# A change to a kernel

A Trainium2 kernel in raw Bass for eight cores. Each change is traced through the code before it is run; then its result is given, and at the end why.

## The inputs

From the reference program:

~~~python
kernel_name = 'mk_flamingo_gated_d4_seqx_r8_32a6c6'
~~~

The reference program's inputs, by name, type and shape, before any split over the cores:

~~~text
x: float32 [16, 64, 512]
ctx_4096: float32 [16, 64, 512]
pos_BxS2: int32 [16, 64]
mask_BxSxS2_ik0: int32 [16, 64, 64]
g_xattn: float32 [4]
g_ffn: float32 [4]
L0_xattn_Wq: float32 [512, 4096]
L0_xattn_Wk: float32 [512, 512]
L0_xattn_Wv: float32 [512, 512]
L0_xattn_Wo: float32 [4096, 512]
L0_ffn_w_gate: float32 [256, 512]
L0_ffn_s_wgate: float32 [256]
L0_ffn_w_up: float32 [256, 512]
L0_ffn_s_wup: float32 [256]
L0_ffn_w_down: float32 [512, 256]
L0_ffn_s_wdown: float32 [512]
L0_ffn_inv_gate: float32 [512]
L0_ffn_inv_up: float32 [512]
L0_ffn_inv_inter: float32 [256]
L1_xattn_Wq: float32 [512, 4096]
L1_xattn_Wk: float32 [512, 1024]
L1_xattn_Wv: float32 [512, 1024]
L1_xattn_Wo: float32 [4096, 512]
L1_ffn_W_org: float32 [512, 512]
L1_ffn_lora_down: float32 [8, 512, 64]
L1_ffn_lora_up: float32 [8, 64, 512]
L1_ffn_lora_keys: float32 [8, 128]
L1_ffn_Wq: float32 [128, 512]
L2_xattn_Wq: float32 [1536, 512]
L2_xattn_Wk: float32 [384, 512]
L2_xattn_Wv: float32 [384, 512]
L2_xattn_Wo: float32 [512, 1536]
L2_ffn_W_base: float32 [512, 512]
L2_ffn_b_base: float32 [512]
L2_ffn_W_router: float32 [8, 512]
L2_ffn_A: float32 [8, 16, 512]
L2_ffn_B: float32 [8, 512, 16]
L3_ffn_w_gate_up: float32 [2752, 512]
L3_ffn_w_down: float32 [512, 1376]
~~~

## The kernel

This version passes the check below. Parts that the changes do not touch are left out, as marked.

~~~python
from contextlib import ExitStack
import numpy as np
import concourse.bass as bass
from concourse import mybir
CORES = 8
P = 128
B, S, D = 16, 64, 512
BC = B // CORES
KC = D // P
G = 4
BANK = 512
HIDDEN = 2.0 ** 64
FAR = -3.0e38
# ... lines 14 to 16 left out
GUESS_SCALE = ROOT_SCALE ** (1 / 3)
ROOT_GUESS = 519895977.0
I0, I3 = 256, 1376
# ... lines 20 to 25 stand in the diff
POSITIONS = 512
SUMMED_BY_DVE = (0,)
HD = (128, 128, 96)
# ... lines 29 to 35 left out
ALU, ACT, AX_X = mybir.AluOpType, mybir.ActivationFunctionType, mybir.AxisListType.X
# ... lines 37 to 43 left out
def signals(step):
    kind = step[0]
# ... lines 46 to 48 left out
        return dict(act=["hi"])
    if kind == "LO":
        return dict(dve=["lo"])
    if kind == "LN":
        root = ["half", "guess", "a", "y", "t", "q", "r"]
        return dict(dve=["z", "stats", "moments"] + root + CENTRED[step[1]] if step[1] in CENTRED else ["stats", "moments"] + root + ["z"])
    if kind == "TURN":
        return dict(pe=["turned"], act=["hi0", "hi1"], dve=["lo"])
    if kind == "SPREAD":
        return dict(act=["spread"])
    if kind == "GATES":
        return dict(act=["gates"])
    if kind == "ROPE":
        return dict(pe=["table"], dve=["table"])
    if kind == "HOT":
        return dict(dve=["pos", "neg", "wrap", "clip", "hot"])
    if kind == "MASK":
        return dict(dve=["magic", "one", "far"])
    if kind == "BLANK":
        return dict(pool=["blank"])
    if kind == "KEYS":
        return dict(pe=["made"]) if step[1] == 1 else dict(pe=["made"], act=["out"])
    if kind == "KROPE":
        return dict(dve=["cosed", "sined"], pool=["out"])
    if kind == "KTURN":
        return dict(pe=["turned"], act=["out"])
    if kind == "VALUES":
        return dict(pe=["made"], act=["out"])
    if kind == "QUERIES":
        return dict(pe=["made"]) if step[1] == 1 else dict(pe=["made"], act=["out"])
    if kind == "QROPE":
        return dict(dve=["cosed", "sined", "out"]) if step[1] in SUMMED_BY_DVE else dict(dve=["cosed", "sined"], pool=["out"])
    if kind == "QTURN":
        return dict(pe=["turned"], act=["out"]) if step[1] == 1 else dict(pe=["turned"], dve=["out"])
    if kind == "SCORES":
        return dict(pe=["made"], dve=["bias"], act=["exp"])
    if kind == "SCALE":
        return dict(dve=["inv"], pool=["p"])
    if kind == "PTURN":
        return dict(pe=["turned"], act=["out"])
    if kind == "PV":
        return dict(pe=["made"], act=["hi"], dve=["lo"])
    if kind == "WO":
        return dict(pe=["made"])
    if kind in ("OUT", "ADD1", "ADD3"):
        return dict(dve=["x"])
    if kind == "QUANT0":
        return dict(pool=["product1"], dve=["product0"] + [w + c for w in ("amax", "scale", "inverse", "q") for c in "01"])
    if kind == "QTURN0":
        return dict(pe=["turned"], act=["out"])
    if kind == "GATE0":
        return dict(pe=["made"], act=["tanh"], dve=["gate", "up", "silu", "gated", "clipped"])
    if kind == "QUANT0I":
        return dict(dve=["product", "amax", "scale", "inverse", "q"])
    if kind == "DOWN0":
        return dict(pe=["made"], dve=["scaled", "x"])
    if kind in ("LORA1", "BASE1", "BASE1LO", "UP1", "BASE2", "BASE2LO"):
        return dict(pe=["made"])
    if kind in ("MEAN1", "ROUTE1"):
        return dict(pe=["made"], dve=["out"])
    if kind == "SCORE1":
        return dict(pe=["made"], act=["exp"], dve=["max", "bias", "inv", "coef"])
    if kind == "COEF1":
        return dict(dve=["out"])
    if kind == "HTURN1":
        return dict(pe=["turned"], act=["hi"], dve=["lo"])
    if kind == "ROUTE2":
        return dict(pe=["made"], dve=["top", "where", "index", "gap", "den", "w1", "w2", "o1", "o2", "w", "hw"], act=["exp"])
    if kind == "BIAS2":
        return dict(pool=["gated", "x"])
    if kind == "HTURN2":
        return dict(pe=["turned"], act=["hi"], dve=["lo"])
# ... lines 121 to 139 stand in the diff
        return dict(pe=["turned"], act=["hi"], dve=["lo"])
    if kind == "DOWN3":
        return dict(pe=["made"])
    raise ValueError(kind)
def banks(step):
    kind = step[0]
    me = lambda bank, who, event: {bank: (who, step, event)}
# ... lines 147 to 153 left out
        bank = "q%d" % (step[2] % 2)
# ... lines 155 to 160 left out
        bank = "q%d" % (step[2] % 2)
# ... lines 162 to 188 left out
    if kind == "HTURN1":
        return me("v", "dve", "lo")
    if kind == "ROUTE2":
        return me("q0", "dve", "hw")
    if kind == "BASE2":
        return {"o": ("dve", ("ADD2",), "x")}
# ... lines 195 to 212 stand in the diff
        return me(("t", "p")[step[1] % 2], "dve", "lo")
    if kind == "DOWN3":
        return {"o": ("dve", ("ADD3",), "x")} if step[1] == 0 else {}
    return {}
def tiles_of(step):
    kind = step[0]
# ... lines 219 to 234 left out
    if kind in ("BASE1", "BASE1LO"):
# ... lines 236 to 240 left out
    if kind in ("BASE2", "BASE2LO"):
# ... lines 242 to 266 left out
FEED0 = """lo lo OUT:0 LN:f0 hi VALUES:1:1 lo hi hi KEYS:1:1 hi hi WARM:p:9:0 hi QUANT0 lo hi QTURN0:0 KROPE:0 lo
    QTURN0:1 lo GATE0 QUANT0I hi hi WARM:p:12:1 KROPE:1 KTURN:0 QTURN0:2 lo DOWN0 KTURN:1 LN:a1 TURN:a1 hi hi lo
# ... lines 269 to 277 stand in the diff
    kind, *rest = word.split(":")
    return (kind, *(int(r) if r.isdigit() else r if r == "ctx" or len(r) == 1 else (r[0], int(r[1])) for r in rest))
# ... lines 280 to 304 left out
    for step in main:
# ... lines 306 to 312 left out
    def split(queue, before=None):
# ... lines 314 to 323 left out
    for step in main:
# ... lines 325 to 336 left out
INPUTS = [("x", D, F32, 0), ("ident", P, F32, 0), ("ctx", D, F32, 1), ("gates", 16, F32, 1), ("pos", P, I32, 8),
          ("rope", POSITIONS // P * 2 * P, F32, 8), ("mask", BC * S, I32, 8), ("ffn0", 3 * D + 3 * I0, F32, 12),
          ("route1", KC * ROUTER + EXPERTS + P, F32, 26), ("bias2", D + 16, F32, 32), ("fourier", 14 * P, F32, 36)]
def build(nc, dram, y):
# ... lines 341 to 343 left out
    for step in steps:
# ... lines 345 to 349 left out
    for step in steps:
        for bank, reader in banks(step).items():
# ... lines 352 to 354 left out
    def at(who, step, event):
        return events[who, step, event]
    with ExitStack() as ctx:
        def sb(name, cols, dt=F32, stack=ctx):
            return stack.enter_context(nc.sbuf_tensor(name, [P, cols], dt))
        def sem(name):
            return ctx.enter_context(nc.semaphore(name))
        done = {e: sem(e + "_done") for e in ENGINES}
        pe_done, act_done, dve_done, pool_done = (done[e] for e in ENGINES)
        loaded = {name: sem("loaded_" + name) for name, *_ in INPUTS}
        tile_in = [sem("tile_in%d" % i) for i in range(RAW_SLOTS)]
        stored = sem("stored")
        x, ctxn, zn = sb("x_sb", D), sb("ctx_sb", D), sb("zn", D)
        zT, ctxT = sb("zT", 2 * KC * P, F32R), sb("ctxT", 2 * KC * P, F32R)
        hid = sb("hid", 2 * KC * BC * 2 * S, F32R)
        ident, gates, tg = sb("ident_sb", P), sb("gates_sb", 16), sb("tanh_gates", 8)
# ... lines 371 to 386 left out
        KT, V = sb("KT", 8 * P, F32, attn), sb("V", 8 * P, F32, attn)
        inner = ExitStack()
        QT = [sb("QT%d" % i, BC * G * S, F32, inner) for i in range(2)]
        prob = [sb("prob%d" % i, BC * (G // 2 * P + S), F32, inner) for i in range(2)]
        PT = sb("PT", G * P, F32, inner)
# ... lines 392 to 395 left out
        q0t, q0 = sb("q0t", 2 * D + I0, F32, ff0), sb("q0", 2 * D + I0, F32, ff0)
        qT0 = sb("qT0", 2 * D + I0, F32R, ff0)
        gu0, th0, in0, y0 = sb("gu0", 2 * I0, F32, ff0), sb("th0", I0, F32, ff0), sb("in0", I0, F32, ff0), sb("y0", D, F32, ff0)
        sc0 = sb("sc0", 16, F32, ff0)
        ff0.close()
        ff1 = ExitStack()
        mean1, same1 = sb("mean1", KC * P, F32, ff1), sb("same1", P, F32, ff1)
        q1, rt1 = sb("q1", P, F32, ff1), sb("rt1", 32, F32, ff1)
        h1, hT1 = sb("h1", D, F32, ff1), sb("hT1", 2 * D, F32R, ff1)
# ... lines 405 to 416 stand in the diff
        hT3 = sb("hT3", 2 * CHUNKS3 * P, F32R)
        bank = {n: ctx.enter_context(nc.psum_tensor("bank_" + n, [P, BANK], F32))
                for n in ("q0", "q1", "t", "s0", "s1", "p", "v", "o")}
        zTv, ctxTv = (t[:, :].rearrange("p (a k t) -> p a k t", a=2, k=KC) for t in (zT, ctxT))
        keys_of = hid[:, :].rearrange("p (a k b c) -> p a k b c", a=2, k=KC, b=BC)
        both_of = hid[:, :].rearrange("p (a k c) -> p a k c", a=2, k=KC)
        splitv = [w[:, :].rearrange("p (a c) -> p a c", a=2) for w in split]
        otv = [o[:, :].rearrange("p (a g b q) -> p a g b q", a=2, g=G, b=BC) for o in OT]
# ... lines 425 to 430 stand in the diff
                 "rope": rope[:, :], "mask": mraw[:, :], "ffn0": inv0[:, :], "route1": route1[:, :], "bias2": bias2[:, :],
                 "fourier": four[:, :]}
        def run(me, handlers):
# ... lines 434 to 438 left out
            def one(step, event):
                count[0] += 1
                assert events[me, step, event] == count[0], (me, step, event)
                return 1
# ... lines 443 to 445 left out
        def _(sp):
            waiting = list(INPUTS)
            offset = 0
            for i in range(len(tiles) + 1):
                while waiting and (waiting[0][3] <= i or i == len(tiles)):
# ... lines 451 to 453 left out
                    sp.dma_start(loads[name], dram[name]).then_inc(loaded[name], 16)
# ... lines 455 to 471 left out
        def _(pe):
            one = counter("pe")
            def bank_free(step, name):
                if bank_before[step, name] is not None:
                    pe.wait_ge(done[bank_before[step, name][0]], at(*bank_before[step, name]))
# ... lines 477 to 484 left out
            def three(out, lhs, rhs, first=True, last=True, lhs_hi=None, lhs_lo=None, rhs_lo=None, part=slice(3)):
# ... lines 486 to 488 left out
                for a, b, lo in passes[part]:
                    if lo is not None:
                        pe.wait_ge(dve_done, lo)
                    for i in range(len(lhs)):
                        if lhs_hi is not None and a == b == 0 and i == len(lhs) // 2:
                            pe.wait_ge(act_done, lhs_hi)
                        mm = pe.matmul(out, lhs[i][a], rhs[i][b], start=first and i == a == b == 0,
# ... lines 496 to 642 left out
            def quantized(out, c, w, w_lo, n, k0, width):
                for a in range(2):
                    if a == 1:
                        pe.wait_ge(dve_done, w_lo)
                    for k in range(n):
                        mm = pe.matmul(out, qT0[:, c * D + k * P:c * D + (k + 1) * P], w[:, a, k * D + k0:k * D + k0 + width],
                                       start=k == 0 and a == 0, stop=k == n - 1 and a == 1)
                return mm
            def gate0(step):
# ... lines 652 to 655 left out
                for c in range(2):
                    mm = quantized(bank["v"][:, c * I0:(c + 1) * I0], c, w, w_lo, KC, c * I0, I0)
# ... lines 658 to 680 left out
            def route2(step):
                from_latents(step, ("route2",), "q0", EXPERTS * RANK + EXPERTS)
            def mean1_(step):
# ... lines 684 to 686 left out
                for k in range(KC):
                    mm = pe.matmul(bank["s0"][:, k * P:(k + 1) * P], zn[:, k * P:(k + 1) * P], same1[:, :], start=True, stop=True)
                mm.then_inc(pe_done, one(step, "made"))
            def route1_(step):
                bank_free(step, "s1")
                pe.wait_ge(dve_done, at("dve", ("MEAN1",), "out"))
                for k in range(KC):
                    mm = pe.matmul(bank["s1"][:, 0:P], route1[:, k * ROUTER:(k + 1) * ROUTER], mean1[:, k * P:(k + 1) * P],
                                   start=k == 0, stop=k == KC - 1)
                mm.then_inc(pe_done, one(step, "made"))
# ... lines 697 to 701 left out
            def h_turn1(step):
                pe.wait_ge(dve_done, at("dve", ("COEF1",), "out"))
                bank_free(step, "v")
                for k in range(KC):
                    mm = pe.transpose(bank["v"][:, k * P:(k + 1) * P], h1[:, k * P:(k + 1) * P], ident[:, :])
                mm.then_inc(pe_done, one(step, "turned"))
            def up1(step):
                w = tile_split(("up1",))
                pe.wait_ge(act_done, at("act", ("HTURN1",), "hi"))
                three(bank["o"][:, :], [[hT1[:, a * D + k * P:a * D + (k + 1) * P] for a in range(2)] for k in range(KC)],
                      [[w[:, a, k * D:(k + 1) * D] for a in range(2)] for k in range(KC)], first=False,
                      lhs_lo=at("dve", ("HTURN1",), "lo")).then_inc(pe_done, one(step, "made"))
            def h_turn2(step):
                pe.wait_ge(dve_done, at("dve", ("ROUTE2",), "hw"))
                bank_free(step, "t")
                pe.transpose(bank["t"][:, 0:P], h2[:, :], ident[:, :]).then_inc(pe_done, one(step, "turned"))
            def add2(step):
                w = tile_split(("up2",))
                pe.wait_ge(act_done, at("act", ("HTURN2",), "hi"))
                three(bank["o"][:, :], [[hT2[:, a * P:(a + 1) * P] for a in range(2)]], [[w[:, a, 0:D] for a in range(2)]], first=False,
# ... lines 722 to 764 stand in the diff
                latents_in = transposed(("f", 3))
                w, w_lo = tile_hi(("gate3", m))
                o, n = GATE_BANKS[m % 3], 2 * gate_columns(m)
                bank_free(step, o)
                three(bank[o][:, 0:n], latents(), [[w[:, a, k * n:(k + 1) * n] for a in range(2)] for k in range(KC)], **latents_in, rhs_lo=w_lo
                      ).then_inc(pe_done, one(step, "made"))
            def h_turn3(step):
                m = step[1]
                pe.wait_ge(dve_done, at("dve", ("GATE3", m), "h"))
                o = ("t", "p")[m % 2]
                bank_free(step, o)
                for i in range(-(-gate_columns(m) // P)):
                    n = chunk_rows(2 * m + i)
                    mm = pe.transpose(bank[o][0:n, i * P:(i + 1) * P], h3[m % 2][:, i * P:i * P + n], ident[:, :])
                mm.then_inc(pe_done, one(step, "turned"))
            def down3(step):
                d = step[1]
                w = tile_split(("down3", d))
# ... lines 783 to 786 left out
                own = range(4 * d, min(4 * d + 4, CHUNKS3))
                hv = hT3[:, :].rearrange("p (a c t) -> p a c t", a=2, c=CHUNKS3)
                three(bank["o"][:, :], [[hv[0:chunk_rows(c), a, c, :] for a in range(2)] for c in own],
                      [[w[0:chunk_rows(c), a, (c % 4) * D:(c % 4 + 1) * D] for a in range(2)] for c in own],
                      d == 0, own[-1] == CHUNKS3 - 1,
                      lhs_lo=at("dve", last, "lo")).then_inc(pe_done, one(step, "made"))
# ... lines 793 to 800 stand in the diff
            def copy(dst, src, step, event, **scaled):
                act.activation(dst, src, ACT.Copy, **scaled).then_inc(act_done, one(step, event))
# ... lines 803 to 808 left out
            def turn(step):
                act.wait_ge(pe_done, at("pe", step, "turned"))
                for h in range(2):
                    own = slice(h * D // 2, (h + 1) * D // 2)
                    copy((ctxT if step[1] == "ctx" else zT)[:, own], bank["t"][:, own], step, "hi%d" % h)
            def spread(step):
                act.wait_ge(dve_done, at("dve", ("TURN", step[1]), "lo"))
# ... lines 816 to 821 left out
            def gate_tanh(step):
                act.wait_ge(loaded["gates"], 16)
# ... lines 824 to 847 left out
            def exp(step):
# ... lines 849 to 855 left out
                for t in range(G):
                    dst = own_keys(prob[g % 2])[:, t // (G // 2), t % (G // 2), :] if lay == 1 else prob[g % 2][:, t * P:(t + 1) * P]
                    c = (g % 2) * G + t
                    ins = act.activation(dst, bank["s%d" % (g % 2)][:, t * n:(t + 1) * n], ACT.Exp, bias=bias[:, c:c + 1], scale=-1.0,
# ... lines 860 to 894 left out
            def route1_exp(step):
                act.wait_ge(dve_done, at("dve", step, "bias"))
                act.activation(rt1[:, 8:16], bank["p"][:, 0:EXPERTS], ACT.Exp, bias=rt1[:, 1:2], scale=float(1.0 / np.sqrt(ROUTER)),
                               accum_out=rt1[:, 2:3]).then_inc(act_done, one(step, "exp"))
            def h_turn1(step):
                act.wait_ge(pe_done, at("pe", step, "turned"))
                copy(hT1[:, 0:D], bank["v"][:, :], step, "hi")
            def route2(step):
                act.wait_ge(dve_done, at("dve", step, "gap"))
                act.activation(rt2[:, 20:21], rt2[:, 19:20], ACT.Exp).then_inc(act_done, one(step, "exp"))
            def h_turn2(step):
# ... lines 906 to 926 stand in the diff
                act.wait_ge(pe_done, at("pe", step, "made"))
                if m:
                    act.wait_ge(dve_done, at("dve", ("GATE3", m - 1), "gated"))
                else:
                    act.wait_ge(dve_done, at("dve", ("LN", ("f", 3)), "tanh"))
                act.activation(th3[:, 0:n], bank[GATE_BANKS[m % 3]][:, 0:n], ACT.Tanh, scale=ln[:, 9:10]).then_inc(act_done, one(step, "tanh"))
            hv3 = hT3[:, :].rearrange("p (a c) -> p a c", a=2)
            def h_turn3(step):
                m = step[1]
                n, rows = -(-gate_columns(m) // P) * P, chunk_rows(2 * m)
                act.wait_ge(pe_done, at("pe", step, "turned"))
# ... lines 938 to 945 stand in the diff
            def then(step, event, ins):
                ins.then_inc(dve_done, one(step, event))
                dve.wait_ge(dve_done, at("dve", step, event))
            root, scaled_gate, half_root, half_square, row_sum = ln[:, 12:13], ln[:, 9:10], ln[:, 9:10], ln[:, 15:16], ln[:, 16:17]
            def gated_add(step, src, scalar):
                dve.scalar_tensor_tensor(x[:, :], src, scalar, x[:, :], ALU.mult, ALU.add, accum_out=row_sum).then_inc(dve_done, one(step, "x"))
            def split_lo(step):
                _, i, h = step
                dve.wait_ge(act_done, at("act", ("HI", i, h), "hi"))
                w = splitv[i % SPLIT_SLOTS]
# ... lines 956 to 962 stand in the diff
                    dve.wait_ge(loaded["x"], 16)
                else:
                    dve.wait_ge(dve_done, at("dve", X_FROM[tag], "x"))
                if tag in CENTRED:
                    dve.tensor_scalar(zn[:, :], x[:, :], float(D), row_sum, ALU.mult, ALU.subtract).then_inc(dve_done, one(step, "z"))
                then(step, "stats", dve.bn_stats(ln[:, 0:6], x[:, :]))
# ... lines 969 to 998 left out
            def rope_hot(step):
# ... lines 1000 to 1006 left out
                for c in range(POSITIONS // P):
                    ins = dve.tensor_scalar(hot[:, c * P:(c + 1) * P], pf, gates[:, 8 + c:9 + c], None, ALU.is_equal)
# ... lines 1009 to 1015 left out
                dve.tensor_copy(one_r[:, :], ident[:, :]).then_inc(dve_done, one(step, "one"))
# ... lines 1017 to 1107 left out
            def gate0(step):
                dve.wait_ge(pe_done, at("pe", step, "made"))
                for c, event in enumerate(("gate", "up")):
                    own = slice(c * I0, (c + 1) * I0)
# ... lines 1112 to 1129 left out
                dve.tensor_copy(mean1[:, :], bank["s0"][:, :]).then_inc(dve_done, one(step, "out"))
            def route1_(step):
                dve.wait_ge(pe_done, at("pe", step, "made"))
                dve.tensor_copy(q1[:, :], bank["s1"][:, 0:P]).then_inc(dve_done, one(step, "out"))
# ... lines 1134 to 1143 left out
                dve.tensor_tensor(per_expert(h1[:, :]), per_expert(bank["q0"][:, :]),
                                  rt1[:, 16:24].unsqueeze(2).broadcast_to([P, EXPERTS, RANK1]), ALU.mult).then_inc(dve_done, one(step, "out"))
            def h_turn1(step):
# ... lines 1147 to 1151 left out
            def route2(step):
                n, rt, b = EXPERTS * RANK, rt2, bank["q0"]
                dve.wait_ge(pe_done, at("pe", step, "made"))
                dve.wait_ge(loaded["bias2"], 16)
# ... lines 1156 to 1159 left out
                dve.wait_ge(act_done, at("act", step, "exp"))
# ... lines 1161 to 1163 left out
                for i in range(2):
                    dve.tensor_scalar(rt[:, 32 + 8 * i:40 + 8 * i], bias2[:, D:D + EXPERTS], rt[:, 16 + i:17 + i],
                                      rt[:, 22 + i:23 + i], ALU.is_equal, ALU.mult).then_inc(dve_done, one(step, "o%d" % (i + 1)))
                dve.wait_ge(dve_done, at("dve", step, "o2"))
                then(step, "w", dve.tensor_tensor(rt[:, 48:56], rt[:, 32:40], rt[:, 40:48], ALU.add))
                dve.scalar_tensor_tensor(h2[:, :].rearrange("p (e r) -> p e r", e=EXPERTS), b[:, 0:n].rearrange("p (e r) -> p e r", e=EXPERTS), 2.0,
                                         rt[:, 48:56].unsqueeze(2).broadcast_to([P, EXPERTS, RANK]), ALU.mult, ALU.mult).then_inc(dve_done, one(step, "hw"))
            def h_turn2(step):
                dve.wait_ge(act_done, at("act", step, "hi"))
                dve.tensor_tensor(hT2[:, P:2 * P], bank["t"][:, 0:P], f(hT2[:, 0:P]), ALU.subtract).then_inc(dve_done, one(step, "lo"))
            def add2(step):
                dve.wait_ge(pe_done, at("pe", step, "made"))
# ... lines 1176 to 1213 stand in the diff
                n, b = gate_columns(m), bank[GATE_BANKS[m % 3]]
                dve.wait_ge(act_done, at("act", step, "tanh"))
                if m >= 2:
                    dve.wait_ge(pe_done, at("pe", ("HTURN3", m - 2), "turned"))
                then(step, "gated", dve.scalar_tensor_tensor(t3[:, 0:n], th3[:, 0:n], 1.0, b[:, 0:n], ALU.add, ALU.mult))
                then(step, "h", dve.scalar_tensor_tensor(h3[m % 2][:, 0:n], t3[:, 0:n], half_square, b[:, n:2 * n], ALU.mult, ALU.mult))
            hv3 = hT3[:, :].rearrange("p (a c) -> p a c", a=2)
            def h_turn3(step):
# ... lines 1222 to 1224 left out
                own = slice(m * GATE3, m * GATE3 + n)
                dve.tensor_tensor(hv3[0:rows, 1, own], bank[("t", "p")[m % 2]][0:rows, 0:n], f(hv3[0:rows, 0, own]), ALU.subtract
                                  ).then_inc(dve_done, one(step, "lo"))
            def add3(step):
                dve.wait_ge(pe_done, at("pe", ("DOWN3", (CHUNKS3 - 1) // 4), "made"))
                gated_add(step, bank["o"][:, :], tg[:, 7:8])
# ... lines 1231 to 1237 stand in the diff
            one = counter("pool")
            def blank(step):
                pool.wait_ge(dve_done, at("dve", ("DOWN0",), "x"))
                for i in range(2):
                    ins = pool.memset(prob[i][:, :], 0.0)
                ins.then_inc(pool_done, one(step, "blank"))
            def rotated(step, dst, free):
# ... lines 1245 to 1247 left out
                pool.tensor_tensor(dst[:, :], turned[0][:, :], turned[1][:, :], ALU.add).then_inc(pool_done, one(step, "out"))
# ... lines 1249 to 1255 left out
            def scale_probs(step):
                _, lay, g = step
                pool.wait_ge(dve_done, at("dve", step, "inv"))
                pr = own_keys(prob[g % 2]) if lay == 1 else blocks(prob[g % 2][:, 0:G * P], P)
                inv = blocks(sinv[:, (g % 2) * G:(g % 2 + 1) * G], 1).broadcast_to(pr.shape)
                pool.tensor_tensor(pr, pr, inv, ALU.mult).then_inc(pool_done, one(step, "p"))
# ... lines 1262 to 1273 left out
def constants():
    inv = (1.0 / np.float32(10000.0) ** (np.arange(0, P, 2, dtype=np.float32) / np.float32(P))).astype(np.float32)
# ... lines 1276 to 1279 left out
    def fourier(n):
# ... lines 1281 to 1285 left out
        swap = np.concatenate([imag[:, fc], real[:, fs]], 1)
        swap[:, [0, h]] = 0.0
        wc = np.where((fc == 0) | (fc == h), 1.0, 2.0)[:, None] / n
        same = np.concatenate([wc * np.cos(a)[fc], (2.0 / n) * np.cos(a)[fs]], 0)
# ... lines 1290 to 1295 left out
    fwd, swap, same, cross = fourier(2 * S)
# ... lines 1297 to 1324 left out
        kind = name[0]
        if kind in ("q", "k", "v"):
# ... lines 1327 to 1371 left out
    for core in range(CORES):
        own = slice(core * BC, (core + 1) * BC)
        mask = a["mask_BxSxS2_ik0"][own].transpose(1, 0, 2).reshape(S, BC * S)
        cores.append(dict(every, x=a["x"][own].reshape(P, D), ctx=a["ctx_4096"][own].reshape(P, D),
                          pos=rows(a["pos_BxS2"][own].reshape(-1)), mask=np.concatenate([mask] * (P // S), 0)))
# ... lines 1377 to 1387 left out
~~~

## The check

Each version is built for the chip and then run in the instruction-level simulator with its race detector on. The run must end, and the outputs must be finite and agree with the reference within bounds. A version can fail by a data race, a semaphore race, a deadlock, NaN or inf, wrong values, a read of memory that it has not written, or a refusal by the build. The simulator fills memory that was never written with NaN and refuses most reads of bytes that still belong to an earlier tile.

## Change 1, to the kernel above

~~~diff
--- before.py
+++ after.py
@@ -20,6 +20,9 @@
 EXPERTS, RANK, RANK1, ROUTER = 8, 16, 64, 128
 GATE3 = 256
 GATE_BANKS = ("q0", "q1", "s0")
+MIX_BANKS = (("s0", "s1"), ("p", "v"))
+MIX_COLS = D // 2
+N3 = MIX_COLS // S
 TILES3 = -(-I3 // GATE3)
 CHUNKS3 = -(-I3 // P)
 CENTRED = {("a", 1): ["table"], ("f", 1): ["gate", "same"], ("f", 2): ["gate"], ("f", 3): ["tanh", "gated"]}
@@ -121,19 +124,25 @@
     if kind == "ADD2":
         return dict(pe=["made"], dve=["x"])
     if kind == "CONTEXT3":
-        return dict(pe=["k", "kswap", "v0", "v1"], act=["v0", "v1"])
+        return dict(pe=["made"], act=["out"])
+    if kind == "VALUES3":
+        return dict(pe=["made"], act=["v0", "v1"])
     if kind == "FORWARD3":
-        return dict(pe=["q"], act=["q"], dve=["same", "swap"])
+        return dict(pe=["q"], dve=["products"])
     if kind == "INVERSE3":
-        return dict(pe=["corr"], act=["corr"])
+        return dict(pe=["corr"])
+    if kind == "TOP3":
+        return dict(dve=["top", "drop", "shift"], act=["terms", "exp"])
     if kind == "LAGS3":
-        return dict(dve=["top", "shift", "rest", "weights", "sum", "inv", "w"], act=["exp"])
+        return dict(dve=["rest", "sum", "inv", "weights", "w"])
     if kind == "WTURN3":
         return dict(pe=["turned"], act=["out"])
     if kind == "MIX3":
-        return dict(pe=["w0", "s0", "w1", "s1"], dve=["w0", "s0", "w1", "s1"])
+        return dict(pe=["made"], dve=["p0", "p1"])
     if kind == "RESULT3":
-        return dict(pe=["made"], dve=["x"])
+        return dict(pe=["made"])
+    if kind == "JOIN3":
+        return dict(dve=["x"])
     if kind == "GATE3":
         return dict(pe=["made"], act=["tanh"], dve=["gated", "h"])
     if kind == "HTURN3":
@@ -195,18 +204,19 @@
     if kind == "HTURN2":
         return me("t", "dve", "lo")
     if kind == "CONTEXT3":
-        return {"s0": ("dve", ("FORWARD3",), "same"), "s1": ("dve", ("FORWARD3",), "swap"),
-                "p": ("act", step, "v0"), "v": ("act", step, "v1")}
+        return me("s%d" % step[1], "act", "out")
+    if kind == "VALUES3":
+        return {"p": ("act", step, "v0"), "v": ("act", step, "v1")}
     if kind == "FORWARD3":
-        return me("q0", "act", "q")
+        return {"q0": ("dve", ("FORWARD3", 1), "products")} if step[1] == 0 else {}
     if kind == "INVERSE3":
-        return me("q1", "act", "corr")
+        return {"q1": ("dve", ("LAGS3", 1), "rest")} if step[1] == 0 else {}
     if kind == "WTURN3":
-        return me("t", "act", "out")
+        return {"t": ("act", ("WTURN3", 1), "out")} if step[1] == 0 else {}
     if kind == "MIX3":
-        return {"q0": ("dve", step, "w0"), "q1": ("dve", step, "s0"), "s0": ("dve", step, "w1"), "s1": ("dve", step, "s1")}
+        return {MIX_BANKS[step[1]][b]: ("dve", step, "p%d" % b) for b in range(BC)}
     if kind == "RESULT3":
-        return me("o", "dve", "x")
+        return {"o": ("dve", ("JOIN3",), "x")} if step[1] == 0 else {}
     if kind == "GATE3":
         return me(GATE_BANKS[step[1] % 3], "dve", "h")
     if kind == "HTURN3":
@@ -269,9 +279,9 @@
     lo"""
 FEED1 = """OUT:1 LN:f1 WARM:v:11:3 TURN:f1 hi lo MEAN1 lo LORA1 hi hi ROUTE1 SCORE1 COEF1 BASE1 HTURN1 lo BASE1LO hi hi
     lo UP1 WARM:v:15:4 ADD1 LN:a2 TURN:a2 lo lo lo hi"""
-FEED2 = """CONTEXT3 OUT:2 LN:f2 BIAS2 TURN:f2 ROUTE2 hi BASE2 HTURN2 hi lo BASE2LO ADD2 WARM:v:16:5"""
-MIX = """hi LN:a3 lo hi FORWARD3 lo WARM:v:4:6 hi hi INVERSE3 WARM:v:28:7 lo LAGS3 WTURN3 lo lo MIX3 lo lo RESULT3
-    WARM:v:7:8"""
+FEED2 = """OUT:2 LN:f2 BIAS2 CONTEXT3:0 TURN:f2 CONTEXT3:1 ROUTE2 hi BASE2 VALUES3 HTURN2 hi lo BASE2LO ADD2 WARM:v:16:5"""
+MIX = """hi LN:a3 lo hi FORWARD3:0 FORWARD3:1 lo INVERSE3:0 INVERSE3:1 hi hi TOP3:0 LAGS3:0 TOP3:1 WTURN3:0 MIX3:0 lo
+    LAGS3:1 WTURN3:1 RESULT3:0 MIX3:1 lo lo lo RESULT3:1 JOIN3 WARM:v:7:8"""
 FEED3 = """LN:f3 TURN:f3 GATE3:0 hi hi lo GATE3:1 hi hi lo lo GATE3:2 lo HTURN3:0 hi hi lo GATE3:3 hi hi lo lo HTURN3:1
     lo GATE3:4 HTURN3:2 hi GATE3:5 HTURN3:3 hi DOWN3:0 lo lo HTURN3:4 DOWN3:1 HTURN3:5 ADD3 DOWN3:2"""
 def step_of(word):
@@ -405,12 +415,13 @@
         ff1.close()
         attn.close()
         l3 = ExitStack()
-        va3 = [sb("va3_%d" % i, D, F32, l3) for i in range(2)]
+        va3, ka3 = sb("va3", 2 * D, F32, l3), sb("ka3", 2 * D, F32, l3)
         ff2 = ExitStack()
         h2, hT2, rt2, ix2 = sb("h2", P, F32, ff2), sb("hT2", 2 * P, F32R, ff2), sb("rt2", 64, F32, ff2), sb("ix2", 8, U32, ff2)
         ff2.close()
-        qa3, pr3, co3, ex3 = sb("qa3", D, F32, l3), sb("pr3", 6 * D, F32, l3), sb("co3", D, F32, l3), sb("ex3", D, F32, l3)
+        pr3, mix3, ex3 = sb("pr3", 2 * D, F32, l3), sb("mix3", 4 * D, F32, l3), sb("ex3", D, F32, l3)
         w3, wT3, top3, sm3 = sb("w3", D, F32, l3), sb("wT3", D, F32, l3), sb("top3", 64, F32, l3), sb("sm3", 16, F32, l3)
+        terms3 = sb("terms3", 64, F32, l3)
         l3.close()
         th3, t3 = sb("th3", GATE3), sb("t3", GATE3)
         h3 = [sb("h3_%d" % i, GATE3) for i in range(2)]
@@ -425,6 +436,10 @@
         f = lambda t: t.bitcast(F32)
         own_keys = lambda t: t[:, :].rearrange("p (b c) -> p b c", b=BC)[:, :, 0:G // 2 * P].rearrange("p b (j k) -> p b j k", j=G // 2)[:, :, :, 0:S]
         blocks = lambda t, n: t.rearrange("p (b j k) -> p b j k", b=BC, k=n)
+        spectra = lambda t, h: t[:, :].rearrange("p (i c) -> p i c", i=2)[:, :, h * MIX_COLS:(h + 1) * MIX_COLS]
+        pair = lambda t: t.rearrange("p (i c) -> p i c", i=2)
+        twice = lambda t: t.unsqueeze(1).broadcast_to([P, 2, MIX_COLS])
+        per_lag = lambda t, h: t[:, h * MIX_COLS:(h + 1) * MIX_COLS].rearrange("p (n t) -> p n t", t=S)
         heads = lambda t, lay: t[:, 0:G * HD[lay]].rearrange("p (g d) -> p g d", g=G)
         scale_of = lambda lay: float(1.0 / np.sqrt(HD[lay]))
         loads = {"ident": ident[:, :], "ctx": ctxn[:, :], "x": x[:, :], "gates": gates[:, :], "pos": pos[:, 0:P].bitcast(I32),
@@ -722,43 +737,66 @@
                       lhs_lo=at("dve", ("HTURN2",), "lo")).then_inc(pe_done, one(step, "made"))
             FO = lambda i: four[:, i * P:(i + 1) * P]
             def context3(step):
+                i = step[1]
                 pe.wait_ge(loaded["fourier"], 16)
-                for o, i, event in (("s0", 0, "k"), ("s1", 1, "kswap"), ("p", 4, "v0"), ("v", 5, "v1")):
+                bank_free(step, "s%d" % i)
+                pe.matmul(bank["s%d" % i][:, :], FO(i), ctxn[:, :], start=True, stop=True).then_inc(pe_done, one(step, "made"))
+            def values3(step):
+                pe.wait_ge(loaded["fourier"], 16)
+                for b, o in enumerate(("p", "v")):
                     bank_free(step, o)
-                    pe.matmul(bank[o][:, :], FO(i), ctxn[:, :], start=True, stop=True).then_inc(pe_done, one(step, event))
+                    own = slice(b * S, (b + 1) * S)
+                    mm = pe.matmul(bank[o][:, :], FO(4 + b)[own, :], ctxn[own, :], start=True, stop=True)
+                mm.then_inc(pe_done, one(step, "made"))
             def forward3(step):
+                h = step[1]
                 pe.wait_ge(dve_done, at("dve", ("LN", ("a", 3)), "z"))
-                bank_free(step, "q0")
-                pe.matmul(bank["q0"][:, :], FO(0), zn[:, :], start=True, stop=True).then_inc(pe_done, one(step, "q"))
+                own = slice(h * MIX_COLS, (h + 1) * MIX_COLS)
+                if h == 0:
+                    bank_free(step, "q0")
+                pe.matmul(bank["q0"][:, own], FO(0), zn[:, own], start=True, stop=True).then_inc(pe_done, one(step, "q"))
             def inverse3(step):
-                pe.wait_ge(dve_done, at("dve", ("FORWARD3",), "swap"))
-                bank_free(step, "q1")
-                for c in range(KC):
+                h = step[1]
+                pe.wait_ge(dve_done, at("dve", ("FORWARD3", h), "products"))
+                if h == 0:
+                    bank_free(step, "q1")
+                for c in range(MIX_COLS // P):
+                    o = h * MIX_COLS + c * P
                     for i in range(2):
-                        mm = pe.matmul(bank["q1"][:, c * P:(c + 1) * P], pr3[:, (4 + i) * D + c * P:(4 + i) * D + (c + 1) * P], FO(2 + i),
-                                       start=i == 0, stop=i == 1)
+                        k = (2 * h + i) * MIX_COLS + c * P
+                        mm = pe.matmul(bank["q1"][:, o:o + P], pr3[:, k:k + P], FO(2 + i), start=i == 0, stop=i == 1)
                 mm.then_inc(pe_done, one(step, "corr"))
             def weights_turn3(step):
-                pe.wait_ge(dve_done, at("dve", ("LAGS3",), "w"))
-                bank_free(step, "t")
-                for c in range(KC):
-                    mm = pe.transpose(bank["t"][:, c * P:(c + 1) * P], w3[:, c * P:(c + 1) * P], ident[:, :])
+                h = step[1]
+                pe.wait_ge(dve_done, at("dve", ("LAGS3", h), "w"))
+                if h == 0:
+                    bank_free(step, "t")
+                for c in range(MIX_COLS // P):
+                    own = slice(h * MIX_COLS + c * P, h * MIX_COLS + (c + 1) * P)
+                    mm = pe.transpose(bank["t"][:, own], w3[:, own], ident[:, :])
                 mm.then_inc(pe_done, one(step, "turned"))
-            def mix3(step):
-                pe.wait_ge(act_done, at("act", ("WTURN3",), "out"))
-                for b in range(2):
-                    for i, name in enumerate("ws"):
-                        o = ("q0", "q1", "s0", "s1")[2 * b + i]
-                        bank_free(step, o)
-                        pe.matmul(bank[o][:, :], FO(6 + 2 * i + b), wT3[:, :], start=True, stop=True
-                                  ).then_inc(pe_done, one(step, "%s%d" % (name, b)))
+            def mix3_(step):
+                h = step[1]
+                pe.wait_ge(act_done, at("act", ("WTURN3", h), "out"))
+                for b in range(BC):
+                    bank_free(step, MIX_BANKS[h][b])
+                for i in range(2):
+                    for b in range(BC):
+                        own = slice(b * S, (b + 1) * S)
+                        mm = pe.matmul(bank[MIX_BANKS[h][b]][:, i * MIX_COLS:(i + 1) * MIX_COLS], FO(6 + 2 * i + b)[own, :],
+                                       wT3[own, h * MIX_COLS:(h + 1) * MIX_COLS], start=True, stop=True)
+                mm.then_inc(pe_done, one(step, "made"))
             def result3(step):
-                bank_free(step, "o")
-                for b in range(2):
-                    for i, name in enumerate("ws"):
-                        pe.wait_ge(dve_done, at("dve", ("MIX3",), "%s%d" % (name, b)))
-                        mm = pe.matmul(bank["o"][:, :], FO(10 + 2 * b + i), pr3[:, (2 * b + i) * D:(2 * b + i + 1) * D],
-                                       start=b + i == 0, stop=b + i == 2)
+                h = step[1]
+                if h == 0:
+                    bank_free(step, "o")
+                pe.wait_ge(dve_done, at("dve", ("MIX3", h), "p1"))
+                for i in range(2):
+                    for b in range(BC):
+                        own = slice(b * S, (b + 1) * S)
+                        k = ((2 * h + b) * 2 + i) * MIX_COLS
+                        mm = pe.matmul(bank["o"][own, h * MIX_COLS:(h + 1) * MIX_COLS], FO(10 + 2 * b + i)[:, own],
+                                       mix3[:, k:k + MIX_COLS], start=i == 0, stop=i == 1)
                 mm.then_inc(pe_done, one(step, "made"))
             def gate3(step):
                 m = step[1]
@@ -793,8 +831,8 @@
             run("pe", dict(WARM=warm, TURN=turn, ROPE=rope_tables, KEYS=keys, KTURN=keys_turn, VALUES=values, QUERIES=queries, QTURN=queries_turn,
                            SCORES=scores, PTURN=probs_turn, PV=probs_values, WO=output, QTURN0=quants_turn, GATE0=gate0, DOWN0=down0,
                            LORA1=lora1, MEAN1=mean1_, ROUTE1=route1_, SCORE1=score1, BASE1=base1, BASE1LO=base1_lo, HTURN1=h_turn1, UP1=up1, ROUTE2=route2, BASE2=base2, BASE2LO=base2_lo,
-                           HTURN2=h_turn2, ADD2=add2, CONTEXT3=context3, FORWARD3=forward3, INVERSE3=inverse3, WTURN3=weights_turn3,
-                           MIX3=mix3, RESULT3=result3, GATE3=gate3, HTURN3=h_turn3, DOWN3=down3))
+                           HTURN2=h_turn2, ADD2=add2, CONTEXT3=context3, VALUES3=values3, FORWARD3=forward3, INVERSE3=inverse3, WTURN3=weights_turn3,
+                           MIX3=mix3_, RESULT3=result3, GATE3=gate3, HTURN3=h_turn3, DOWN3=down3))
         @block.scalar
         def _(act):
             one = counter("act")
@@ -906,21 +944,26 @@
                 act.wait_ge(pe_done, at("pe", step, "turned"))
                 copy(hT2[:, 0:P], bank["t"][:, 0:P], step, "hi")
             def context3(step):
+                i = step[1]
+                act.wait_ge(pe_done, at("pe", step, "made"))
+                copy(ka3[:, i * D:(i + 1) * D], bank["s%d" % i][:, :], step, "out")
+            def values3(step):
+                act.wait_ge(pe_done, at("pe", step, "made"))
                 for b, o in enumerate(("p", "v")):
-                    act.wait_ge(pe_done, at("pe", step, "v%d" % b))
-                    copy(va3[b][:, :], bank[o][:, :], step, "v%d" % b)
-            def forward3(step):
-                act.wait_ge(pe_done, at("pe", step, "q"))
-                copy(qa3[:, :], bank["q0"][:, :], step, "q")
-            def inverse3(step):
-                act.wait_ge(pe_done, at("pe", step, "corr"))
-                copy(co3[:, :], bank["q1"][:, :], step, "corr")
-            def lags3(step):
+                    copy(va3[:, b * D:(b + 1) * D], bank[o][:, :], step, "v%d" % b)
+            def top3_(step):
+                h = step[1]
+                own = slice(h * 8 * N3, (h + 1) * 8 * N3)
+                act.wait_ge(dve_done, at("dve", step, "drop"))
+                act.activation(terms3[:, own], terms3[:, own], ACT.Exp).then_inc(act_done, one(step, "terms"))
                 act.wait_ge(dve_done, at("dve", step, "shift"))
-                act.activation(ex3[:, :], ex3[:, :], ACT.Exp).then_inc(act_done, one(step, "exp"))
+                act.activation(ex3[:, h * MIX_COLS:(h + 1) * MIX_COLS], ex3[:, h * MIX_COLS:(h + 1) * MIX_COLS], ACT.Exp
+                               ).then_inc(act_done, one(step, "exp"))
             def weights_turn3(step):
+                h = step[1]
                 act.wait_ge(pe_done, at("pe", step, "turned"))
-                copy(wT3[:, :], bank["t"][:, :], step, "out")
+                own = slice(h * MIX_COLS, (h + 1) * MIX_COLS)
+                copy(wT3[:, own], bank["t"][:, own], step, "out")
             def gate3(step):
                 m = step[1]
                 n = gate_columns(m)
@@ -938,8 +981,8 @@
                 copy(hv3[0:rows, 0, m * GATE3:m * GATE3 + n], bank[("t", "p")[m % 2]][0:rows, 0:n], step, "hi")
             run("act", dict(HI=split_hi, TURN=turn, SPREAD=spread, GATES=gate_tanh, KEYS=keys, KTURN=keys_turn, VALUES=values, QUERIES=queries,
                             SCORES=exp, PTURN=probs_turn, PV=probs_values, QTURN0=quants_turn, QTURN=queries_turn, GATE0=gate0,
-                            SCORE1=route1_exp, HTURN1=h_turn1, ROUTE2=route2, HTURN2=h_turn2, CONTEXT3=context3, FORWARD3=forward3,
-                            INVERSE3=inverse3, LAGS3=lags3, WTURN3=weights_turn3, GATE3=gate3, HTURN3=h_turn3))
+                            SCORE1=route1_exp, HTURN1=h_turn1, ROUTE2=route2, HTURN2=h_turn2, CONTEXT3=context3, VALUES3=values3,
+                            TOP3=top3_, WTURN3=weights_turn3, GATE3=gate3, HTURN3=h_turn3))
         @block.vector
         def _(dve):
             one = counter("dve")
@@ -956,7 +999,7 @@
                 dve.tensor_tensor(w[:, 1, half(i, h)], raw[i % RAW_SLOTS][:, half(i, h)], f(w[:, 0, half(i, h)]), ALU.subtract
                                   ).then_inc(dve_done, one(step, "lo"))
             X_FROM = {("f", 0): ("OUT", 0), ("a", 1): ("DOWN0",), ("f", 1): ("OUT", 1), ("a", 2): ("ADD1",), ("f", 2): ("OUT", 2),
-                      ("a", 3): ("ADD2",), ("f", 3): ("RESULT3",)}
+                      ("a", 3): ("ADD2",), ("f", 3): ("JOIN3",)}
             def norm(step):
                 tag = step[1]
                 if tag == ("a", 0):
@@ -1176,38 +1219,51 @@
                 dve.wait_ge(pool_done, at("pool", ("BIAS2",), "x"))
                 gated_add(step, bank["o"][:, :], scaled_gate)
             def forward3(step):
-                dve.wait_ge(act_done, at("act", step, "q"))
-                for i, (o, event) in enumerate((("s0", "same"), ("s1", "swap"))):
-                    dve.wait_ge(pe_done, at("pe", ("CONTEXT3",), ("k", "kswap")[i]))
-                    dve.tensor_tensor(pr3[:, (4 + i) * D:(5 + i) * D], bank[o][:, :], qa3[:, :], ALU.mult).then_inc(dve_done, one(step, event))
+                h = step[1]
+                for i in range(2):
+                    dve.wait_ge(act_done, at("act", ("CONTEXT3", i), "out"))
+                dve.wait_ge(pe_done, at("pe", step, "q"))
+                dve.tensor_tensor(pair(pr3[:, 2 * h * MIX_COLS:2 * (h + 1) * MIX_COLS]), spectra(ka3, h),
+                                  twice(bank["q0"][:, h * MIX_COLS:(h + 1) * MIX_COLS]), ALU.mult).then_inc(dve_done, one(step, "products"))
+            def top3_(step):
+                h, corr = step[1], bank["q1"]
+                dve.wait_ge(pe_done, at("pe", ("INVERSE3", h), "corr"))
+                for n in range(h * N3, (h + 1) * N3):
+                    ins = dve.max(top3[:, 8 * n:8 * n + 8], corr[:, n * S:(n + 1) * S])
+                then(step, "top", ins)
+                own = slice(h * 8 * N3, (h + 1) * 8 * N3)
+                lead = lambda width: top3[:, own.start:own.stop:8].unsqueeze(2).broadcast_to([P, N3, width])
+                dve.tensor_tensor(terms3[:, own].rearrange("p (n k) -> p n k", k=8), top3[:, own].rearrange("p (n k) -> p n k", k=8), lead(8),
+                                  ALU.subtract).then_inc(dve_done, one(step, "drop"))
+                dve.tensor_tensor(per_lag(ex3, h), per_lag(corr, h), lead(S), ALU.subtract).then_inc(dve_done, one(step, "shift"))
             def lags3(step):
-                n = D // S
-                per_channel = lambda t: t.rearrange("p (c t) -> p c t", c=n)
-                dve.wait_ge(act_done, at("act", ("INVERSE3",), "corr"))
-                for c in range(n):
-                    ins = dve.max(top3[:, 8 * c:8 * c + 8], co3[:, c * S:(c + 1) * S])
-                then(step, "top", ins)
-                lead = top3[:, 0:8 * n:8].unsqueeze(2).broadcast_to([P, n, S])
-                dve.tensor_tensor(per_channel(ex3[:, :]), per_channel(co3[:, :]), lead, ALU.subtract).then_inc(dve_done, one(step, "shift"))
-                for c in range(n):
-                    ins = dve.match_replace(w3[:, c * S:(c + 1) * S], top3[:, 8 * c:8 * c + 8], co3[:, c * S:(c + 1) * S], FAR)
+                h, corr = step[1], bank["q1"]
+                own = slice(h * N3, (h + 1) * N3)
+                inv = slice(8 + h * N3, 8 + (h + 1) * N3)
+                dve.wait_ge(dve_done, at("dve", ("TOP3", h), "top"))
+                for n in range(own.start, own.stop):
+                    ins = dve.match_replace(w3[:, n * S:(n + 1) * S], top3[:, 8 * n:8 * n + 8], corr[:, n * S:(n + 1) * S], FAR)
                 ins.then_inc(dve_done, one(step, "rest"))
-                dve.wait_ge(dve_done, at("dve", step, "rest"))
-                dve.wait_ge(act_done, at("act", step, "exp"))
-                then(step, "weights", dve.scalar_tensor_tensor(w3[:, :], w3[:, :], FAR, ex3[:, :], ALU.is_equal, ALU.mult))
-                then(step, "sum", dve.tensor_reduce(sm3[:, 0:n], per_channel(w3[:, :]), AX_X, ALU.add))
-                then(step, "inv", dve.reciprocal(sm3[:, 8:8 + n], sm3[:, 0:n]))
-                dve.tensor_tensor(per_channel(w3[:, :]), per_channel(w3[:, :]), sm3[:, 8:8 + n].unsqueeze(2).broadcast_to([P, n, S]), ALU.mult
+                dve.wait_ge(act_done, at("act", ("TOP3", h), "terms"))
+                dve.tensor_reduce(sm3[:, own], terms3[:, 8 * own.start:8 * own.stop].rearrange("p (n k) -> p n k", k=8), AX_X, ALU.add
+                                  ).then_inc(dve_done, one(step, "sum"))
+                dve.wait_ge(dve_done, at("dve", step, "sum"))
+                dve.reciprocal(sm3[:, inv], sm3[:, own]).then_inc(dve_done, one(step, "inv"))
+                dve.wait_ge(act_done, at("act", ("TOP3", h), "exp"))
+                w = w3[:, h * MIX_COLS:(h + 1) * MIX_COLS]
+                then(step, "weights", dve.scalar_tensor_tensor(w, w, FAR, ex3[:, h * MIX_COLS:(h + 1) * MIX_COLS], ALU.is_equal, ALU.mult))
+                dve.tensor_tensor(per_lag(w3, h), per_lag(w3, h), sm3[:, inv].unsqueeze(2).broadcast_to([P, N3, S]), ALU.mult
                                   ).then_inc(dve_done, one(step, "w"))
-            def mix3(step):
-                for b in range(2):
-                    dve.wait_ge(act_done, at("act", ("CONTEXT3",), "v%d" % b))
-                    for i, name in enumerate("ws"):
-                        dve.wait_ge(pe_done, at("pe", step, "%s%d" % (name, b)))
-                        dve.tensor_tensor(pr3[:, (2 * b + i) * D:(2 * b + i + 1) * D], bank[("q0", "q1", "s0", "s1")[2 * b + i]][:, :],
-                                          va3[b][:, :], ALU.mult).then_inc(dve_done, one(step, "%s%d" % (name, b)))
-            def result3(step):
+            def mix3_(step):
+                h = step[1]
                 dve.wait_ge(pe_done, at("pe", step, "made"))
+                for b in range(BC):
+                    dve.wait_ge(act_done, at("act", ("VALUES3",), "v%d" % b))
+                    k, v = (2 * h + b) * 2 * MIX_COLS, b * D + h * MIX_COLS
+                    dve.tensor_tensor(pair(mix3[:, k:k + 2 * MIX_COLS]), pair(bank[MIX_BANKS[h][b]][:, :]), twice(va3[:, v:v + MIX_COLS]), ALU.mult
+                                      ).then_inc(dve_done, one(step, "p%d" % b))
+            def join3(step):
+                dve.wait_ge(pe_done, at("pe", ("RESULT3", 1), "made"))
                 gated_add(step, bank["o"][:, :], tg[:, 3:4])
             def gate3(step):
                 m = step[1]
@@ -1231,7 +1287,7 @@
             run("dve", dict(LO=split_lo, LN=norm, TURN=turn, HOT=rope_hot, ROPE=rope_table, MASK=mask, KROPE=keys_rope, QROPE=queries_rope,
                             QTURN=queries_turn, SCORES=scores, SCALE=inverse_sums, PV=probs_values, OUT=out, QUANT0=quant0, GATE0=gate0,
                             QUANT0I=quant0_inner, DOWN0=down0, MEAN1=mean1_, ROUTE1=route1_, SCORE1=score1, COEF1=coef1, HTURN1=h_turn1, ADD1=add1, ROUTE2=route2,
-                            HTURN2=h_turn2, ADD2=add2, FORWARD3=forward3, LAGS3=lags3, MIX3=mix3, RESULT3=result3, GATE3=gate3,
+                            HTURN2=h_turn2, ADD2=add2, FORWARD3=forward3, TOP3=top3_, LAGS3=lags3, MIX3=mix3_, JOIN3=join3, GATE3=gate3,
                             HTURN3=h_turn3, ADD3=add3))
         @block.gpsimd
         def _(pool):
~~~

### Trace

**Step 1. The hunks in order.**
- Constants: `MIX_BANKS`, `MIX_COLS` = 256 and `N3` = 4 are new.
- `signals`: CONTEXT3 and VALUES3 are separated. FORWARD3, INVERSE3, LAGS3, WTURN3, MIX3 and RESULT3 take a half index. TOP3 and JOIN3 are new.
- `banks`: q0, q1, t and o are registered once, at half 0, with a later reader. MIX3 takes s0/s1, then p/v.
- `FEED2` and `MIX`: new order, and two WARM words are gone.
- SBUF: `ka3`, `mix3` and `terms3` are new, `pr3` shrinks, `qa3` and `co3` go.
- View lambdas: `spectra`, `pair`, `twice`, `per_lag`.
- PE handlers work in halves; some use 64-row or 64-column operands.
- PE, ACT and DVE handler tables follow. ACT loses the q0 and q1 copies, and DVE now reads those banks itself. `X_FROM` names JOIN3.

**Step 2. Do event counts match the handlers?** `one` asserts the order.
- DVE TOP3 issues top, drop, shift. ACT TOP3 issues terms, exp. LAGS3 issues rest, sum, inv, weights, w.
- MIX3 has one PE "made", then p0 and p1. VALUES3 has one PE "made", then v0 and v1. RESULT3 has only PE "made"; JOIN3 has DVE "x".
- All agree with the printed lists. The queue-building code is left out; how it orders steps beyond the words is not printed.

**Step 3. Indices and space.**
- Products, h=0: `pr3[:, 0:512]` seen as [P,2,256]. h=1: 512:1024, which ends at the size 2·D.
- INVERSE3 reads k = (2h+i)·256 + c·128. First 0, last (2+1)·256+128 = 896, ending at 1024.
- `mix3`: k = ((2h+b)·2+i)·256. Last is 7·256 = 1792, ending at 2048 = 4·D.
- `sm3`: sums 0:8, inverses 8:16. `terms3` and `top3`: 32 per half, 64 in all.
- The l3 columns were 13·D+80 and are 13·D+144, a growth of 256 bytes per partition. No space sum is needed.

**Step 4. Do `va3` and `ka3` overwrite live attention data?** They lie where attn was released. ACT writes them after `act.wait_ge(pe_done, at("pe", step, "made"))`, and the words put CONTEXT3 after OUT:2. The Trainium skill's TensorE page says matmuls complete in program order, so PE readers of older KT or V data are finished. Tiles in the left-out lines 371 to 386 cannot be placed. `pr3` and later tiles lie over ff2; FORWARD3 follows ADD2 on DVE, and ADD2 waits for the PE reader of `hT2`. On the printed lines this closes.

**Step 5. 64-row matmuls.** VALUES3 and MIX3 put b=0 on rows 0:64 and b=1 on rows 64:128, with lhs and rhs starting together. Could two row tiles write one bank? VALUES3 uses p for b=0 and v for b=1. MIX3:0 uses s0 for b=0 and s1 for b=1; MIX3:1 uses p and v. Each bank sees one row tile within a step. Both i halves use `start=True` in one bank; the second clears only bits, and neither group accumulates. Whether the dropped rows are zero rests on the `four` constants, left out.

**Step 6. RESULT3 accumulation.** For h=0, i=0 with b=0 starts on o[0:64], and b=1 on o[64:128]. The quadrants are different, so the second start does not clear the first. i=1 then adds. For h=1 the start clears bits over both column halves, but columns 0:256 are finished and keep their data. JOIN3 waits for RESULT3:1 "made". Correct.

**Step 7. FORWARD3, the shared bank q0.** PE for h=0 waits for "z" and `bank_free`, writes q0[:, 0:256], and increments "q". For h=1 the lines are `pe.wait_ge(dve_done, ... "z")`, already met, then `if h == 0: bank_free`, skipped, then the matmul into q0[:, 256:512]. The words place FORWARD3:1 directly behind FORWARD3:0.

DVE for h=0 waits for "q" of half 0 and for the context copies, then issues a `tensor_tensor` whose input is `twice(bank["q0"][:, 0:256])`.

Does anything order the h=1 matmul against that DVE read? DVE waits only for half 0's "q", which the matmul of half 1 does not precede. PE waits for nothing of FORWARD3:0's products before half 1; its first such wait is in INVERSE3:0, later on the queue. Neither direction has an edge. Both touch all four quadrants of the 2 KiB bank q0, at disjoint columns.

Disjoint columns do not help: the skill's PSUM page states that a TensorE write and a VectorE read in one bank and quadrant at once raise a collision even at disjoint columns, and that guarding goes by bank rather than address. DVE is released exactly when the second matmul begins.

**Step 8. The same shape on q1.** INVERSE3:0 writes q1[:, 0:256]. INVERSE3:1 waits for FORWARD3:1 "products", skips `bank_free`, and writes q1[:, 256:512]. DVE TOP3:0 waits only for INVERSE3:0 "corr", then runs `dve.max` over q1[:, 0:64] through q1[:, 192:256]. Products of half 1 precede TOP3:0 on DVE, so PE's second half and these maxima are released independently. TOP3:0 carries no wait on INVERSE3:1, so this is a second unordered pair.

**Step 9. The same suspicion on t.** ACT WTURN3:0 copies t[:, 0:256]; PE WTURN3:1 writes t[:, 256:512]. Between them on PE stands MIX3:0 with `pe.wait_ge(act_done, at("act", ("WTURN3", h), "out"))`. That line orders the copy before the second transpose, so t is safe, unlike q0 and q1.

**Step 10. Deadlock in the MIX order.** DVE MIX3:0 needs PE MIX3:0, which needs ACT WTURN3:0, which stands behind ACT TOP3:1, which needs DVE TOP3:1. DVE has TOP3:1 ahead of MIX3:0. LAGS3:1, then PE WTURN3:1, then MIX3:1 follow without a cycle.

**Step 11. Operands and DVE chaining.** Each new `tensor_tensor` has one PSUM input and one SBUF input, and writes SBUF. `dve.max` and `match_replace` read q1 directly, a legal VectorE read. "top" is waited for before drop and shift. "sum" is waited for before reciprocal; the "weights" wait, later on the same counter, covers "inv". `top3` and `w3` have writers before each read.

**Step 12. Forecast.** The arithmetic, event counts and queue order hold on the printed lines. The first fault met should be q0: PE's FORWARD3:1 write against DVE's FORWARD3:0 read, with no edge either way; q1 repeats it. The check counts PSUM bank conflicts as data races. The doubt left is whether its detector looks at banks or only at bytes.

Verdict before the run: it fails with a data race (chance of passing: 32 in 100).

### Result

The version failed with a data race.

~~~text
PsumBankConflict: PSUM bank conflict (core 0): DVE READ(bank_q0) and the earlier PE WRITE(bank_q0) both use PSUM bank 0, partitions 0-31, and nothing orders them: the earlier instruction is PE instruction #1172 and engine DVE is only synchronized with PE instructions through #1171.
Prior Instruction I-1864 :  PE Matmult wait:S[dve_done]>=341 out=[dt.float32@bank_q0_set+256:[[512, 128], [1, 256]]] in=[dt.float32@zn_set+256:[[512, 128], [1, 256]], dt.float32@four_set:[[1792, 128], [1, 128]]] start_tensor_calc=True stop_tensor_calc=True tile_size=(128, 128) tile_position=(0, 0)  update:S[pe_done]++1
Current Instruction I-3624 : DVE TensorTensor wait:S[pe_done]>=163 out=[dt.float32@pr3_set:[[1024, 128], [1, 512]]] in=[dt.float32@ka3_set:[[1024, 128], [512, 2], [1, 256]], dt.float32@bank_q0_set:[[512, 128], [0, 2], [1, 256]]] op=AluOpType.mult  update:S[dve_done]++1
~~~

## Trying a fix

Step 7 names this pair: PE #1172 is the half-1 matmul, whose output starts at `bank_q0_set+256`, while the DVE `TensorTensor` on half 0 waits only for `S[pe_done]>=163`. Step 8's q1 pair has the same shape. Giving each half its own bank removes both without joining the halves.

~~~diff
--- before.py
+++ after.py
@@ -22,4 +22,6 @@
 GATE_BANKS = ("q0", "q1", "s0")
 MIX_BANKS = (("s0", "s1"), ("p", "v"))
+FORWARD_BANKS = ("q0", "s0")
+INVERSE_BANKS = ("q1", "p")
 MIX_COLS = D // 2
 N3 = MIX_COLS // S
@@ -209,7 +211,7 @@
         return {"p": ("act", step, "v0"), "v": ("act", step, "v1")}
     if kind == "FORWARD3":
-        return {"q0": ("dve", ("FORWARD3", 1), "products")} if step[1] == 0 else {}
+        return me(FORWARD_BANKS[step[1]], "dve", "products")
     if kind == "INVERSE3":
-        return {"q1": ("dve", ("LAGS3", 1), "rest")} if step[1] == 0 else {}
+        return {INVERSE_BANKS[step[1]]: ("dve", ("LAGS3", step[1]), "rest")}
     if kind == "WTURN3":
         return {"t": ("act", ("WTURN3", 1), "out")} if step[1] == 0 else {}
@@ -753,17 +755,15 @@
                 pe.wait_ge(dve_done, at("dve", ("LN", ("a", 3)), "z"))
                 own = slice(h * MIX_COLS, (h + 1) * MIX_COLS)
-                if h == 0:
-                    bank_free(step, "q0")
-                pe.matmul(bank["q0"][:, own], FO(0), zn[:, own], start=True, stop=True).then_inc(pe_done, one(step, "q"))
+                bank_free(step, FORWARD_BANKS[h])
+                pe.matmul(bank[FORWARD_BANKS[h]][:, own], FO(0), zn[:, own], start=True, stop=True).then_inc(pe_done, one(step, "q"))
             def inverse3(step):
                 h = step[1]
                 pe.wait_ge(dve_done, at("dve", ("FORWARD3", h), "products"))
-                if h == 0:
-                    bank_free(step, "q1")
+                bank_free(step, INVERSE_BANKS[h])
                 for c in range(MIX_COLS // P):
                     o = h * MIX_COLS + c * P
                     for i in range(2):
                         k = (2 * h + i) * MIX_COLS + c * P
-                        mm = pe.matmul(bank["q1"][:, o:o + P], pr3[:, k:k + P], FO(2 + i), start=i == 0, stop=i == 1)
+                        mm = pe.matmul(bank[INVERSE_BANKS[h]][:, o:o + P], pr3[:, k:k + P], FO(2 + i), start=i == 0, stop=i == 1)
                 mm.then_inc(pe_done, one(step, "corr"))
             def weights_turn3(step):
@@ -1225,7 +1225,7 @@
                 dve.wait_ge(pe_done, at("pe", step, "q"))
                 dve.tensor_tensor(pair(pr3[:, 2 * h * MIX_COLS:2 * (h + 1) * MIX_COLS]), spectra(ka3, h),
-                                  twice(bank["q0"][:, h * MIX_COLS:(h + 1) * MIX_COLS]), ALU.mult).then_inc(dve_done, one(step, "products"))
+                                  twice(bank[FORWARD_BANKS[h]][:, h * MIX_COLS:(h + 1) * MIX_COLS]), ALU.mult).then_inc(dve_done, one(step, "products"))
             def top3_(step):
-                h, corr = step[1], bank["q1"]
+                h, corr = step[1], bank[INVERSE_BANKS[step[1]]]
                 dve.wait_ge(pe_done, at("pe", ("INVERSE3", h), "corr"))
                 for n in range(h * N3, (h + 1) * N3):
@@ -1238,5 +1238,5 @@
                 dve.tensor_tensor(per_lag(ex3, h), per_lag(corr, h), lead(S), ALU.subtract).then_inc(dve_done, one(step, "shift"))
             def lags3(step):
-                h, corr = step[1], bank["q1"]
+                h, corr = step[1], bank[INVERSE_BANKS[step[1]]]
                 own = slice(h * N3, (h + 1) * N3)
                 inv = slice(8 + h * N3, 8 + (h + 1) * N3)
~~~

FORWARD3 uses q0 then s0, and INVERSE3 uses q1 then p, so no half is written into a bank that the other half's DVE work reads. MIX3:0 waits for FORWARD3:1 before s0, and MIX3:1 for LAGS3:1 before p; both readers stand earlier on DVE, so no cycle forms. Counts, columns and SBUF space stay equal. The left-out bank bookkeeping and any fault hidden behind this one remain the risk. Chance of passing: 83 in 100.

The patched version deadlocked.

~~~text
DeadlockException: Deadlock detected!
simulate(): machine quiescent with 7 timeline(s) still parked — deadlock:
  Core 0: DVE waits for PE, PE waits for DVE.
  Core 0: DVE is stuck at I-3787 (TensorScalarPtr, kernel.py:994): pe_done (Sem100) is 187 and must be >= 188. PE I-2097 (Matmult, kernel.py:512) would add 1, but comes 9 instructions after I-2087, where PE is stuck.
  Core 0: PE is stuck at I-2087 (EventSemaphore, just before kernel.py:512): dve_done (Sem102) is 411 and must be >= 413. DVE I-3787 (TensorScalarPtr, kernel.py:994) would add 1, but DVE is stuck at it; 1 more instruction would add to it.
  Core 0: SP is stuck at I-188 (DMACopy, kernel.py:481): dve_done (Sem102) is 411 and must be >= 412. DVE I-3787 (TensorScalarPtr, kernel.py:994) would add 1, but DVE is stuck at it; 1 more instruction would add to it.
[cut]
~~~

### A second try, on top of the first

The first fault is gone; another shows that it hid. `pe_done` 163 was FORWARD3:0; counting one PE event per handler on makes DOWN3:2 number 188. So DVE is stuck in ADD3, whose `gated_add` would raise `dve_done` from 411 to 412. PE, at the matmul in `three`, wants 413, added by the one instruction behind ADD3: likely the last weight half's LO, left over after the words. The shortage is countable: the old `MIX` holds seven `lo` words, the changed one holds six, with `hi` at four in both; `FEED2` keeps one `lo`, and `FEED3` is untouched. DOWN3:2 thus waits for a LO behind ADD3, which waits for DOWN3:2. The repair must restore one `lo` to `MIX`. Behind MIX3:1 it gives `FEED3` its old lead.

~~~diff
--- before.py
+++ after.py
@@ -284,5 +284,5 @@
 FEED2 = """OUT:2 LN:f2 BIAS2 CONTEXT3:0 TURN:f2 CONTEXT3:1 ROUTE2 hi BASE2 VALUES3 HTURN2 hi lo BASE2LO ADD2 WARM:v:16:5"""
 MIX = """hi LN:a3 lo hi FORWARD3:0 FORWARD3:1 lo INVERSE3:0 INVERSE3:1 hi hi TOP3:0 LAGS3:0 TOP3:1 WTURN3:0 MIX3:0 lo
-    LAGS3:1 WTURN3:1 RESULT3:0 MIX3:1 lo lo lo RESULT3:1 JOIN3 WARM:v:7:8"""
+    LAGS3:1 WTURN3:1 RESULT3:0 MIX3:1 lo lo lo lo RESULT3:1 JOIN3 WARM:v:7:8"""
 FEED3 = """LN:f3 TURN:f3 GATE3:0 hi hi lo GATE3:1 hi hi lo lo GATE3:2 lo HTURN3:0 hi hi lo GATE3:3 hi hi lo lo HTURN3:1
     lo GATE3:4 HTURN3:2 hi GATE3:5 HTURN3:3 hi DOWN3:0 lo lo HTURN3:4 DOWN3:1 HTURN3:5 ADD3 DOWN3:2"""
~~~

With seven `lo` words again, every LO of `FEED3` takes the index it had before the change, and the last one stands ahead of ADD3, so DOWN3:2 no longer waits behind its own reader. The added LO needs a HI that the unchanged `hi` words already place earlier. The run had nearly reached its end, which leaves mainly the values, such as the 64-row constants, and the left-out queue code as risks. Chance of passing: 88 in 100.

The patched version passed the check.

The patched version passed; it was not run on a chip. The runs confirm the bank repair and the restored `lo`; the q1-to-p lines were never run apart from the others, so no run shows that they were needed. That the last LO fell behind ADD3 was inferred past the left-out queue code, and the pass fits it. The second try's "must restore one `lo` to `MIX`" is too strict: only DOWN3:2's wait was left unmet, so one more `lo` in `FEED3` ahead of ADD3, with its HI in place, would also have fed it. Both faults are cured and the overlap of the halves stays. The price is that s0 is taken until DVE's FORWARD3:1 has read it, and p until LAGS3:1 "rest".

## Why change 1 failed

The PSUM page of the Trainium skill gives the rule: guard by bank and quadrant, not by address. Before the change one matmul filled q0, and the ACT copy waited for its "q", so no later column half could meet a reader. Several matmuls filled q1, but its copy waited for "corr", which only the last of them raised.

The second fault has its own rule. The `hi` and `lo` words place split work in each engine's queue, so a word whose result is needed must stand ahead of any step on the same queue that waits for the consumer of that result. A LO left behind ADD3 on the in-order DVE queue cannot feed DOWN3:2, which ADD3 waits for. The old `MIX` kept its seventh `lo` before RESULT3, and that kept the last LO ahead of ADD3.

A chip would be harmed by the bank pair where the two overlap in time: the PSUM page gives `PSUM_COLLISION`, status 1004 and wrong reads. Overlap is possible with back-to-back matmuls, but this was not run on a chip.

The trace in hindsight. Step 7 decided the first fault, with the right pair and no edge either way. The second was missed. Step 10 looked for a cycle among the MIX handlers alone, and no step counted the `lo` words, though step 1 counted the lost WARM words. Step 12's "queue order hold on the printed lines" is therefore false: `MIX` is one `lo` short, and the first try's run deadlocked.

Step 11 is false where it says "Each new `tensor_tensor` has one PSUM input and one SBUF input". The "drop" subtraction takes `top3` twice, and the rewritten "w" product takes `w3` and `sm3`, so in each both inputs are SBUF. Both are still legal. Step 4's "`pr3` and later tiles lie over ff2" is too wide: the ff2 tiles hold 128 + 256 + 64 + 8 = 456 columns and `pr3` alone has 1024, so only `pr3` lies over them. Its conclusion is unchanged. Step 7's "exactly when the second matmul begins" is a guess: the increment comes at completion, and a following matmul may already be streaming.

The result settles step 12's doubt: the detector looks at banks. Step 8's q1 pair holds in the code, but no run reported it, and the patched version lacks it. Step 9's clearing of t stands: the patched version keeps both halves in t and passed. Steps 2, 4 and 5 rested partly on left-out lines.

To carry over. Any two accesses by different engines to one PSUM bank and quadrant need an order, even at disjoint columns. So when the work in a bank is split into column halves and a consumer starts after the first half, check that something orders the second half's write against that read, in either direction. When a schedule made of words is rewritten, count each kind of word before and after: one lost producer word can push the last producer behind the step that waits for its result.
